# A change to a kernel

A Trainium2 kernel in raw Bass. Each change is traced through the code before it is run; then its result is given, and at the end why.

## The inputs

From the reference program:

~~~python
kernel_name = 'mk_adaln_d1_jaxref_r4_04c994'
~~~

The reference program's inputs, by name, type and shape:

~~~text
L0_attn_hidden_states: float32 [4, 512, 512]
L0_attn_Wq: float32 [512, 384]
L0_attn_Wk: float32 [512, 384]
L0_attn_Wv: float32 [512, 768]
L0_attn_Wa: float32 [512, 6]
L0_attn_Wb: float32 [512, 6]
L0_attn_Wg: float32 [512, 768]
L0_attn_Wo: float32 [768, 512]
L0_attn_conv_wq: float32 [384, 4]
L0_attn_conv_wk: float32 [384, 4]
L0_attn_conv_wv: float32 [768, 4]
L0_attn_A_log: float32 [6]
L0_attn_dt_bias: float32 [6]
L0_attn_norm_weight: float32 [128]
L0_ffn_w_gate: float32 [2048, 512]
L0_ffn_w_up: float32 [2048, 512]
L0_ffn_w_down: float32 [512, 2048]
L0_c: float32 [4, 512]
L0_wmod: float32 [512, 3072]
~~~

## The kernel

This version passes the check below. Parts that the changes do not touch are left out, as marked.

~~~python
import numpy as np
import concourse.bass as bass
from concourse import mybir
NB, SEQ, D, H, DK, DV, FF = 4, 512, 512, 6, 64, 128, 2048
NS = SEQ // 128
HEADS = [0, 2, 4, 1, 3, 5]
EPS = 1e-5
NT1 = 19
CONSTS = ["ident", "SG", "LE", "CH0", "CH1", "BO", "ON", "EP", "LL"]
def constants():
    i = np.arange(128)
    r, c = i[:, None], i[None, :]
    same = (r // 64) == (c // 64)
    m = {
        "ident": r == c,
        "SG": (r > c) & same,
        "LE": (r <= c) & same,
        "CH0": (r < 64) & (c >= 0),
        "CH1": (r >= 64) & (c >= 0),
        "BO": same,
        "ON": np.full((128, 128), 1.0 / 128),
        "EP": np.full((128, 128), EPS * DK),
# ... lines 23 to 32 left out
class Eng:
    def __init__(self, sem):
        self.sem, self.n, self.q, self.seen = sem, 0, [], {}
    def wait(self, *toks):
        for t in toks:
            if t is None:
                continue
            if isinstance(t, (list, tuple)) and t and isinstance(t[0], (list, tuple)):
                self.wait(*t)
                continue
            if not t:
                continue
            sem, v = t
            if self.seen.get(id(sem), 0) < v:
                self.seen[id(sem)] = v
                self.q.append(lambda e, sem=sem, v=v: e.wait_ge(sem, v))
    def op(self, fn, *waits, inc=True):
        self.wait(*waits)
        if not inc:
            self.q.append(fn)
            return None
        self.n += 1
        self.q.append(lambda e: fn(e).then_inc(self.sem, 1))
        return (self.sem, self.n)
    def run(self, e):
        for f in self.q:
            f(e)
class Slot:
    def __init__(self, sem):
        self.sem, self.n = sem, 0
    def start(self, eng, out, in_, *waits):
        eng.wait(*waits)
        self.n += 16
        eng.q.append(lambda e: e.dma_start(out, in_).then_inc(self.sem, 16))
        return (self.sem, self.n)
class Ring:
    def __init__(self, n):
        self.n, self.i, self.free = n, -1, [[] for _ in range(n)]
    def take(self):
        self.i = (self.i + 1) % self.n
        return self.i, self.free[self.i]
def build(nc, x, W1, cw, dtb, alog, nw, Wo, cT, wmod, wg, cst, out):
    f32, f32r = mybir.dt.float32, mybir.dt.float32r
    ALU, ACT = mybir.AluOpType, mybir.ActivationFunctionType
    names = [0]
    def at(off, shape, dt=f32):
        names[0] += 1
        n = 4
        for s in shape[1:]:
            n *= s
        assert off % 32 == 0 and off + n <= 229216, (off, n)
        return nc.alloc_sbuf_tensor_at(f"t{names[0]}", shape, dt, offset=off)
    class Map:
        def __init__(self, base):
            self.p = base
        def new(self, shape, dt=f32):
            n = 4
            for s in shape[1:]:
                n *= s
            t = at(self.p, shape, dt)
            self.p += (n + 31) // 32 * 32
            return t
    scrU = nc.dram_tensor("scrU", (16, 128, 15, 128), f32).ap()
    scrA = nc.dram_tensor("scrA", (NS, 96, 32, 32), f32).ap()
    scrP = nc.dram_tensor("scrP", (NS, 96, 32, 32), f32).ap()
    scrX = nc.dram_tensor("scrX", (16, 128, D), f32).ap()
    M = Map(16384)
    NC_ = len(CONSTS) * 128
    cs = M.new([128, NC_ + 512 + 8])
    C = {n: cs[:, i * 128:(i + 1) * 128] for i, n in enumerate(CONSTS)}
    sel = cs[0:4, NC_:NC_ + 512]
    epsc, onec = cs[:, NC_ + 512:NC_ + 513], cs[:, NC_ + 513:NC_ + 514]
    ident = C["ident"]
# ... lines 106 to 108 left out
    modT = M.new([128, 4, 4, NB])
    gnat = M.new([4, 2, D])
    g, nbeta, beta, nbg = (M.new([128, 16, H]) for _ in range(4))
    EX = M.new([128, NS, 4, 24])
    GC = M.new([128, NS, 2, NB, 3])
    mv, rs = M.new([128, 16, 2]), M.new([128, 16])
    st6 = M.new([128, 2, 6])
    kT = M.new([128, 3, NB * SEQ])
    P = M.new([128, NS, 24, 128])
    top = M.p
    A_ = Map(top)
    Hhi, Hlo = A_.new([128, 4, NB * SEQ], f32r), A_.new([128, 4, NB * SEQ], f32r)
    a_after_h = A_.p
    Wraw = [A_.new([128, 4, 128]) for _ in range(2)]
    Whi = [A_.new([128, 4, 128], f32r) for _ in range(2)]
    Wlo = [A_.new([128, 4, 128], f32r) for _ in range(2)]
    Y = [A_.new([128, SEQ]) for _ in range(2)]
    O = [A_.new([128, SEQ]) for _ in range(3)]
    Am = A_.new([128, 24, 128])
    GMT = A_.new([128, H, 128])
    EV = A_.new([128, H, 128])
# ... lines 130 to 133 left out
    S_ = Map(p_off)
    wm = [S_.new([128, 4, 512]) for _ in range(2)]
    modn = S_.new([4, 6, 512])
    X = [S_.new([128, D]) for _ in range(3)]
    XN = [S_.new([128, D]) for _ in range(2)]
    HF = [S_.new([128, 4, 128]) for _ in range(1)]
    cTt = S_.new([128, 4, 4])
    sgn = S_.new([4, 2, D])
    assert S_.p <= top
    am_off = a_after_h + 11 * 2048
    ab = at(am_off, [12, NB * SEQ])
    zt = at(am_off + 8192, [128, 16, 12])
    z2 = at(am_off + 8192 + 768, [128, 16, H])
    z3 = at(am_off + 8192 + 768 + 384, [128, 16, H])
    B_ = Map(top)
    S = B_.new([128, NB * 3, 128])
    Sg = B_.new([128, 3, 128])
    U = [B_.new([128, 15, 128]) for _ in range(2)]
# ... lines 152 to 158 left out
    XB = [B_.new([128, D]) for _ in range(2)]
    YB = [B_.new([128, D]) for _ in range(2)]
    Wot = B_.new([128, H, D])
    gaB = B_.new([128, NB, D])
    assert B_.p <= 229216, B_.p
    c0 = Map(p_off - 3 * NB * SEQ * 4)
    yacc = c0.new([128, 16, D])
    gbB = c0.new([128, NB, D])
    XC = [c0.new([128, D]) for _ in range(2)]
    xnc_off = c0.p
    XNC = [c0.new([128, D]) for _ in range(2)]
    GF = [at(xnc_off + i * 2048, [128, 512]) for i in range(2)]
    HFC = [c0.new([128, 4, 128]) for _ in range(1)]
    SI = [c0.new([128, 512]) for _ in range(2)]
    FH = [c0.new([128, 512], f32r) for _ in range(4)]
    FL = [c0.new([128, 512], f32r) for _ in range(4)]
    assert c0.p <= top, (c0.p, top)
    C_ = Map(a_after_h)
    Graw = C_.new([128, 3, 512])
    Ghi = [C_.new([128, 3, 512], f32r) for _ in range(4)]
    Glo = [C_.new([128, 3, 512], f32r) for _ in range(4)]
    assert C_.p <= 229216, C_.p
    PSt = nc.alloc_psum_tensor("ps", [128, 8, 512], f32)
    def bank(i):
        return PSt[:, i, :]
    def pair(i):
        return PSt[:, 2 * i:2 * i + 2, 0:384].rearrange("p a (m t) -> p a m t", m=3)
    def heads(t):
        return t.rearrange("p (a m) t -> p a m t", a=2)
    nsem = [0]
    def sem():
        nsem[0] += 1
        return nc.alloc_semaphore(f"s{nsem[0]}")
    PE, V, SC, G, SY = (Eng(sem()) for _ in range(5))
    def slots(n):
        return [Slot(sem()) for _ in range(n)]
    def bc(ap, axis, shape):
        return ap.unsqueeze(axis).broadcast_to(shape)
    def mm(o, l, r, start, stop, last=False, *waits):
        return PE.op(lambda e: e.matmul(o, l, r, start=start, stop=stop, skip_group_check=True), *waits, inc=last)
    def mm3(o, lh, ll, rh, rl, first, stop, last=False):
        mm(o, lh, rh, first, False)
        mm(o, ll, rh, False, False)
        return mm(o, lh, rl, False, stop, last)
    def tr(o, i, idn, last=False, *waits):
        return PE.op(lambda e: e.transpose(o, i, idn), *waits, inc=last)
    def act(o, i, f, *waits, **k):
        return SC.op(lambda e: e.activation(o, i, f, **k), *waits)
    def tt(E, o, a, b, op, *waits):
        return E.op(lambda e: e.tensor_tensor(o, a, b, op), *waits)
    def ts(E, o, a, s1, s2, o1, o2, *waits):
        if s2 is None:
            return E.op(lambda e: e.tensor_scalar(o, a, s1, None, o1), *waits)
        return E.op(lambda e: e.tensor_scalar(o, a, s1, s2, o1, o2), *waits)
    def stt(o, a, s, b, o1, o2, *waits):
        return V.op(lambda e: e.scalar_tensor_tensor(o, a, s, b, o1, o2), *waits)
    def cp(E, o, i, *waits):
        return E.op(lambda e: e.tensor_copy(o, i), *waits)
    SC.q.append(lambda e: e.preload_act_table_set("silu_and_others"))
    k_c, k_cw, k_nw, k_dt, k_al, k_cT = slots(6)
    t_cT = k_cT.start(SY, cTt[:, :, :], cT)
    t_cst = k_c.start(SY, cs[:, :], cst)
    wm_slots = slots(2)
    wm_ring = Ring(2)
    t_wm = []
    def load_mod(i):
        r, free = wm_ring.take()
        t_wm.append((r, wm_slots[r].start(SY, wm[r][:, :, :], wmod[:, :, i * 512:(i + 1) * 512], free)))
    load_mod(0)
    load_mod(1)
    t_cw = k_cw.start(SY, cwt[:, :, :], cw)
    t_nw = k_nw.start(SY, nwt[:, :], nw)
    t_dt = k_dt.start(SY, dtbt[:, :], dtb)
    t_al = k_al.start(SY, nexpA[:, :], alog)
    x_slots = slots(3)
    x_ring = Ring(3)
    def load_x(u):
        s, b = u // 4, u % 4
        r, free = x_ring.take()
        return r, x_slots[r].start(SY, X[r][:, :], x[b, s * 128:(s + 1) * 128, :], free)
    w_slots = slots(2)
    w_ring = Ring(2)
    wh_ring = Ring(2)
    def load_w(j):
        r, free = w_ring.take()
        return r, w_slots[r].start(SY, Wraw[r][:, :, :], W1[j], free)
    t_silu = act(cTt[:, :, :], cTt[:, :, :], ACT.Silu, t_cT)
    SC.q.append(lambda e: e.preload_act_table_set("natural_log_exp_and_others"))
    t_nexp0 = act(nexpA[:, :], nexpA[:, :], ACT.Exp, t_al)
    t_nexp = ts(V, nexpA[:, :], nexpA[:, :], -1.0, None, ALU.mult, None, t_nexp0)
    bfree = [[] for _ in range(8)]
    def split_w(j, ld):
        r, t = ld
        h, free = wh_ring.take()
        a = act(Whi[h][:, :, :], Wraw[r][:, :, :], ACT.Copy, t, free)
        b = tt(V, Wlo[h][:, :, :], Wraw[r][:, :, :], Whi[h][:, :, :].bitcast(f32), ALU.subtract, a, free)
        w_ring.free[r] = [b]
        return h, b
    def mod_rows(i):
        r, t = t_wm[i]
        bk = 4 + i % 2
        PE.wait(t, t_silu, bfree[bk])
        for k in range(4):
            tk = mm(bank(bk)[0:4, :], cTt[:, k, :], wm[r][:, k, :], k == 0, k == 3, k == 3)
        wm_ring.free[r] = [tk]
        if i in (1, 4):
            tm = ts(V, modn[:, i, :], bank(bk)[0:4, :], 1.0, None, ALU.add, None, tk)
        else:
            tm = cp(V, modn[:, i, :], bank(bk)[0:4, :], tk)
        bfree[bk] = [tm]
        return tm
    def mod_cols(i, dst, tm):
        PE.wait(tm, t_cst, bfree[6])
        for k in range(4):
            tk = tr(bank(6)[:, k * 4:k * 4 + 4], modn[:, i, k * 128:(k + 1) * 128], ident[0:4, 0:4], k == 3)
        t = cp(V, modT[:, dst, :, :].rearrange("p k b -> p (k b)"), bank(6)[:, 0:16], tk)
        bfree[6] = [t]
        return t
    m0, m1 = mod_rows(0), mod_rows(1)
    t_sa = mod_cols(0, 0, m0)
    t_ca = mod_cols(1, 1, m1)
    hf_free = [[], []]
    xn_free = [[], []]
    st_free = [[], []]
    def norm_to(u, src, t_src, XNs, HFs, i_sh, i_sc, t_mod, col):
        b = u % 4
        n = u % 2
        a = V.op(lambda e: e.bn_stats(st6[:, n, :], src), t_src, st_free[n])
        a = V.op(lambda e: e.bn_aggr(mv[:, u, :], st6[:, n, :]), a)
        st_free[n] = [a]
        l = act(rs[:, u:u + 1], mv[:, u, 1:2], ACT.Ln, a, bias=epsc)
        l = act(rs[:, u:u + 1], rs[:, u:u + 1], ACT.Exp, l, scale=-0.5)
        t_xn = ts(V, XNs[n][:, :], src, mv[:, u, 0:1], rs[:, u:u + 1], ALU.subtract, ALU.mult, l, xn_free[n])
        bk = 4 + n
        PE.wait(t_xn, bfree[bk])
        for k in range(4):
            tk = tr(bank(bk)[:, k * 128:(k + 1) * 128], XNs[n][:, k * 128:(k + 1) * 128], ident, k == 3)
        xn_free[n] = [tk]
        m = len(HFs) - 1 and n
        for k in range(4):
            t_h = ts(V, HFs[m][:, k, :], bank(bk)[:, k * 128:(k + 1) * 128], modT[:, i_sc, k, b:b + 1],
                     modT[:, i_sh, k, b:b + 1], ALU.mult, ALU.add, tk, t_mod, hf_free[m])
        bfree[bk] = [t_h]
        hi = act(Hhi[:, :, col:col + 128], HFs[m][:, :, :], ACT.Copy, t_h)
        lo = tt(V, Hlo[:, :, col:col + 128], HFs[m][:, :, :], Hhi[:, :, col:col + 128].bitcast(f32), ALU.subtract, hi)
        hf_free[m] = [lo]
        return t_xn, lo
    t_hn = {}
    order = [s * 4 + b for b in range(4) for s in range(4)]
    xl = [load_x(order[0]), load_x(order[1])]
    wl = [load_w(0), load_w(1)]
    for n, u in enumerate(order):
        if n + 2 < 16:
            xl.append(load_x(order[n + 2]))
        s, b = u // 4, u % 4
        r, t = xl[n]
        tx, t_hn[u] = norm_to(u, X[r][:, :], t, XN, HF, 0, 1, [t_sa, t_ca, t_cst], b * SEQ + s * 128)
        x_ring.free[r] = [tx]
    t_hb = [t_hn[12 + b] for b in range(4)]
    load_mod(2)
    load_mod(3)
    def late_mods(early):
        tms = early + [mod_rows(4), mod_rows(5)]
        t_sb, t_cb = mod_cols(3, 2, tms[1]), mod_cols(4, 3, tms[2])
        for n, i in ((0, 2), (1, 5)):
            src = modn[:, i, :]
            a = stt(gnat[:, n, :], src, -1.0, src, ALU.mult, ALU.max, tms[i - 2])
            a = ts(V, gnat[:, n, :], gnat[:, n, :], 0.25, None, ALU.max, None, a)
            c_ = ts(V, sgn[:, n, :], src, 0.0, 2.0, ALU.is_ge, ALU.mult, a)
            c_ = ts(V, sgn[:, n, :], sgn[:, n, :], -1.0, None, ALU.add, None, c_)
            t = tt(V, gnat[:, n, :], gnat[:, n, :], sgn[:, n, :], ALU.mult, c_)
        return t_sb, t_cb, t
    pr = Ring(4)
    def project(h, tw, b):
        i, free = pr.take()
        PE.wait(free, tw, t_hb[b])
        c = slice(b * SEQ, (b + 1) * SEQ)
        for k in range(4):
            t = mm3(bank(i), Whi[h][:, k, :], Wlo[h][:, k, :], Hhi[:, k, c], Hlo[:, k, c], k == 0, k == 3, k == 3)
        return i, t
    y_ring, o_ring = Ring(2), Ring(3)
    o_slots = slots(3)
    def conv(i, t, j):
        y, free = y_ring.take()
        p, yy = bank(i), Y[y]
        w = lambda n: cwt[:, j, n:n + 1]
        a = act(yy[:, :], p, ACT.Copy, t, free, t_cw, scale=w(3))
        for n in (2, 1, 0):
            d = 3 - n
            a = stt(yy[:, d:SEQ], p[:, 0:SEQ - d], w(n), yy[:, d:SEQ], ALU.mult, ALU.add, a)
        pr.free[i] = [a]
        return y, a
    t_scrU = {}
    def store_unit(o, t, tile, b):
        dst = scrU.rearrange("(s b) p j t -> b j p s t", b=4)[b, tile]
        src = O[o][:, :].rearrange("p (s t) -> p s t", s=4)
        tk = o_slots[o].start(SY, dst, src, t)
        o_ring.free[o] = [tk]
        t_scrU[(tile, b)] = tk
    def next_w(j):
        got_w = split_w(j, wl[j])
        if j + 2 < NT1:
            wl.append(load_w(j + 2))
        return got_w
    h, tw = next_w(0)
    for b in range(4):
        i, t = project(h, tw, b)
        t_ab = cp(V, ab[:, b * SEQ:(b + 1) * SEQ], bank(i)[0:12, :], t)
        pr.free[i] = [t_ab]
    wh_ring.free[h] = [t]
    t_k = {}
    SC.q.append(lambda e: e.preload_act_table_set("silu_and_others"))
    for m in range(3):
        h, tw = next_w(1 + m)
        for b in range(4):
            i, t = project(h, tw, b)
            y, a = conv(i, t, m)
            t_k[(m, b)] = act(kT[:, m, b * SEQ:(b + 1) * SEQ], Y[y][:, :], ACT.Silu, a)
            y_ring.free[y] = [t_k[(m, b)]]
        wh_ring.free[h] = [t]
        if m == 0:
            early = [mod_rows(2), mod_rows(3)]
            load_mod(4)
            load_mod(5)
    t_sb, t_cb, t_gn = late_mods(early)
    PE.wait(t_ab, t_cst, bfree[7])
    for u in range(16):
        s, b = u // 4, u % 4
        tk = tr(bank(7)[:, u * 12:u * 12 + 12], ab[:, b * SEQ + s * 128:b * SEQ + s * 128 + 128],
                ident[0:12, 0:12], u == 15)
    t_z = cp(V, zt[:, :, :].rearrange("p u c -> p (u c)"), bank(7)[:, 0:192], tk)
    bfree[7] = [t_z]
    SC.q.append(lambda e: e.preload_act_table_set("natural_log_exp_and_others"))
    sh = [128, 16, H]
# ... lines 393 to 405 left out
    for b in range(4):
        for m in range(3):
# ... lines 408 to 413 left out
            a = act(Y[yb][:, :], bank(bk), ACT.Ln, t)
            bfree[bk] = [a]
            a = act(Y[yb][:, :], Y[yb][:, :], ACT.Exp, a, scale=-0.5)
            t_kn[(m, b)] = tt(V, kT[:, m, c], kT[:, m, c], Y[yb][:, :], ALU.mult, a)
            sq_free[yb] = [t_kn[(m, b)]]
            y_ring.free[yb] = [t_kn[(m, b)]]
    t_kb = [t_kn[(2, b)] for b in range(4)]
    t_p0 = G.op(lambda e: e.memset(P[:, :, :, :], 0.0), t_hb, xn_free, hf_free, t_sb, t_cb, t_gn)
    pairs = Ring(2)
    pairs.free = [[bfree[4], bfree[5]], [bfree[6], bfree[7]]]
    def pfree(i, t):
        pairs.free[i] = [t]
    ab_ring = Ring(2)
    a_slots = [slots(4), slots(4)]
    am_free = []
    gm_free, ev_free = [], []
    t_ex = {}
    def decay_rows(s, b, GMx, Ex, free_gm, free_e):
        u = s * 4 + b
        a = tt(V, GMx[:, :, :], bc(C["SG"], 1, [128, H, 128]), bc(g[:, u, :], 2, [128, H, 128]), ALU.mult,
               t_g, free_gm)
        p, free = pairs.take()
        PE.wait(a, free)
        for par in range(2):
            t = mm(PSt[:, 4 + 2 * p + par, 0:384], C["LE"], GMx[:, 3 * par:3 * par + 3, :], True, True, par == 1)
        e = act(heads(Ex[:, :, :]), pair(2 + p), ACT.Exp, t, free_e)
        pfree(p, e)
        return t, e
    def sums(s):
        p, free = pairs.take()
        bk = bank(4 + 2 * p)
# ... lines 445 to 545 left out
        h, tw = next_w(4 + n)
# ... lines 547 to 561 left out
        wh_ring.free[h] = [t]
# ... lines 563 to 575 left out
    stores = [t_scrU[k] for k in t_scrU]
    allA = p_ready + [o_ring.free]
    t_wo = slots(1)[0].start(SY, Wot[:, :, :], Wo, allA, stores)
    u_slots, u_ring = slots(2), Ring(2)
    xb_slots, xb_ring = slots(2), Ring(2)
    PE.wait(allA)
    V.wait(allA)
    SC.wait(allA)
    G.wait(allA)
    t_s0 = V.op(lambda e: e.memset(S[:, :, :], 0.0))
    t_d0 = V.op(lambda e: e.memset(dl[:, :, :], 0.0))
    def gate_rows(n, dst):
        for b in range(NB):
            p, free = pairs.take()
            bk = bank(4 + 2 * p)
            t = mm(bk, sel[:, b * 128:(b + 1) * 128], gnat[:, n, :], True, True, True, free, t_gn)
            a = act(dst[:, b, :], bk, ACT.Copy, t)
            pfree(p, a)
        return a
# ... lines 595 to 601 left out
    def load_u(u):
        r, free = u_ring.take()
        return r, u_slots[r].start(SY, U[r][:, :, :], scrU[u], allA, stores, free)
# ... lines 605 to 610 left out
        col = slice(b * SEQ + s * 128, b * SEQ + s * 128 + 128)
# ... lines 612 to 615 left out
        p, free = pairs.take()
# ... lines 617 to 621 left out
        n_, free = r2["Kd"].take()
# ... lines 623 to 628 left out
        p, free = pairs.take()
# ... lines 630 to 632 left out
        n_, free = r2["Vb"].take()
# ... lines 634 to 641 left out
        p, free = pairs.take()
# ... lines 643 to 650 left out
        n_, free = r2["QgT"].take()
        o["QgT"] = n_
        act(QgT[n_][:, :, :].rearrange("p m t -> p (m t)"), bank(4 + 2 * p)[:, 0:384], ACT.Copy, t, free)
        n_, free = r2["WT"].take()
# ... lines 655 to 658 left out
        p, free = pairs.take()
# ... lines 660 to 668 left out
        p, free = pairs.take()
# ... lines 670 to 673 left out
        n_, free = r2["PAT"].take()
# ... lines 675 to 741 left out
    x1_slots, x1_ring = slots(2), Ring(2)
    xbl = {}
    def load_xb(u):
        s, b = u // 4, u % 4
        r, free = xb_ring.take()
        xbl[u] = (r, xb_slots[r].start(SY, XB[r][:, :], x[b, s * 128:(s + 1) * 128, :], allA, free))
    load_xb(0)
    load_xb(1)
    t_x1 = {}
    ho = lambda t: t[:, :, :].rearrange("p (a m) t -> p a (m t)", a=2)
    def post(u):
        nonlocal ofree, o2_free, q2_free, oz_free, rr_free
        s, b = u // 4, u % 4
        o = got[u]
        r = o["r"]
        op = PSt[:, 2:4, 0:384]
        a = act(ho(O2), op, ACT.Square, o["t_o"], o2_free)
        q = tt(G, Q2[:, :, :], U[r][:, 0:3, :], U[r][:, 0:3, :], ALU.mult, o["t_u"], q2_free)
        p, free = pairs.take()
        PE.wait(free, a, q)
        for par in range(2):
            mm(PSt[:, 4 + 2 * p + par, 0:384], C["ON"], O2[:, 3 * par:3 * par + 3, :], True, False)
        for par in range(2):
            w = slice(64 * par, 64 * par + 64)
            t = mm(PSt[:, 4 + 2 * p + par, 0:384], C["EP"][w, :], Q2[w, :, :], False, True, par == 1)
        o2_free, q2_free = [t], [t]
        a = act(ho(R), PSt[:, 4 + 2 * p:6 + 2 * p, 0:384], ACT.Ln, t, rr_free)
        pfree(p, a)
        a = act(R[:, :, :], R[:, :, :], ACT.Exp, a, scale=-0.5)
        a = tt(V, ho(OZ), op, ho(R), ALU.mult, a, oz_free)
        ofree = [a]
        rr_free = [a]
        a = tt(G, OZ[:, :, :], OZ[:, :, :], U[r][:, 9:15, :], ALU.mult, a)
        u_ring.free[r] = [a, o["t_o"], t]
        if u + 2 < 16:
            ul.append(load_u(u + 2))
        yield
        p, free = pairs.take()
        PE.wait(free, a, t_wo)
        for h_ in range(6):
            t = mm(bank(4 + 2 * p), OZ[:, h_, :], Wot[:, h_, :], h_ == 0, h_ == 5, h_ == 5)
        oz_free = [t]
        xr, t_x = xbl[u]
        k, free = x1_ring.take()
        a = tt(V, YB[k][:, :], bank(4 + 2 * p), gaB[:, b, :], ALU.mult, t, t_ga, free)
        pfree(p, a)
        a = tt(G, YB[k][:, :], YB[k][:, :], XB[xr][:, :], ALU.add, a, t_x)
        xb_ring.free[xr] = [a]
        t_x1[u] = x1_slots[k].start(SY, scrX[u], YB[k][:, :], a)
        x1_ring.free[k] = [t_x1[u]]
        if u + 2 < 16:
            load_xb(u + 2)
        yield
    def weave(*gens):
        gens = [g_ for g_ in gens if g_ is not None]
        while gens:
            for g_ in list(gens):
                if next(g_, "end") == "end":
                    gens.remove(g_)
    weave(prep(0))
    for u in range(16):
        weave(rec(u), prep(u + 1) if u < 15 else None)
        weave(post(u))
    allB = [(E_.sem, E_.n) for E_ in (PE, V, SC, G)] + [x1_ring.free, xb_ring.free, u_ring.free]
    for E_ in (PE, V, SC, G, SY):
        E_.wait(allB)
    hf_free[:] = [[], []]
    xn_free[:] = [[], []]
    bfree[:] = [[] for _ in range(8)]
    pairs.free = [[], []]
    t_gb = gate_rows(1, gbB)
    bfree[4], bfree[6] = pairs.free[0], pairs.free[1]
    xc_slots, xc_ring = slots(2), Ring(2)
    def load_xc(u, *w):
        r, free = xc_ring.take()
        return r, xc_slots[r].start(SY, XC[r][:, :], scrX[u], t_x1[u], free, *w)
    graw_slot = slots(1)[0]
    graw_free = []
    gw = Ring(4)
    def load_ff(j):
        nonlocal graw_free
        t = graw_slot.start(SY, Graw[:, :, :], wg[j], graw_free)
        r, free = gw.take()
        a = act(Ghi[r][:, :, :], Graw[:, :, :], ACT.Copy, t, free)
        b_ = tt(V, Glo[r][:, :, :], Graw[:, :, :], Ghi[r][:, :, :].bitcast(f32), ALU.subtract, a, free)
        graw_free = [b_]
        return r, b_
    orderc = [s * 4 + b for b in range(4) for s in range(4)]
    xl = [load_xc(orderc[0]), load_xc(orderc[1])]
    fw = {0: load_ff(0), 1: load_ff(1)}
    t_hc = {}
    done_n = 0
    def norm_batch(b):
        for s in range(4):
            u = s * 4 + b
            n = b * 4 + s
            if n >= 2:
                xl.append(load_xc(u))
            r, t = xl[n]
            tx, t_hc[u] = norm_to(u, XC[r][:, :], t, XNC, HFC, 2, 3, [t_sb, t_cb], b * SEQ + s * 128)
            xc_ring.free[r] = [tx]
    SC.q.append(lambda e: e.preload_act_table_set("natural_log_exp_and_others"))
    for b in range(4):
        norm_batch(b)
    SC.q.append(lambda e: e.preload_act_table_set("silu_and_others"))
    gub = Ring(4)
    yb = Ring(4)
    yb.free = [[bfree[4]], [bfree[5]], [bfree[6]], [bfree[7]]]
    si_ring, gf_ring, f_ring = Ring(2), Ring(2), Ring(4)
    xo_slots = slots(2)
    t_y = {}
    outs = []
    NG = 8
    for q in range(NG):
        for b in range(4):
            if b == 2 and q + 1 < NG:
                pass
            c = slice(b * SEQ, (b + 1) * SEQ)
            fs = []
            for jj in range(2):
                j = 2 * q + jj
                w, tw = fw[j]
                i1, free1 = gub.take()
                i2, free2 = gub.take()
                PE.wait(free1, free2, tw, t_hc[12 + b])
                for n, i in ((0, i1), (1, i2)):
                    for k in range(4):
                        kk = slice(k * 128, (k + 1) * 128)
                        t = mm3(bank(i), Ghi[w][:, n, kk], Glo[w][:, n, kk], Hhi[:, k, c], Hlo[:, k, c], k == 0,
                                k == 3, k == 3)
                    if n == 0:
                        z, free = si_ring.take()
                        t_si = act(SI[z][:, :], bank(i), ACT.Silu, t, free)
                        gub.free[i] = [t_si]
                f, free = gf_ring.take()
                a = tt(V, GF[f][:, :], bank(i2), SI[z][:, :], ALU.mult, t, t_si, free)
                gub.free[i2] = [a]
                si_ring.free[z] = [a]
                k, free = f_ring.take()
                hi = act(FH[k][:, :], GF[f][:, :], ACT.Copy, a, free)
                lo = tt(V, FL[k][:, :], GF[f][:, :], FH[k][:, :].bitcast(f32), ALU.subtract, hi, free)
                gf_ring.free[f] = [lo]
                fs.append((k, w, lo))
            for s in range(4):
                u = s * 4 + b
                i, free = yb.take()
                PE.wait(free, fs[0][2], fs[1][2])
                for n, (k, w, _) in enumerate(fs):
                    tk = slice(s * 128, (s + 1) * 128)
                    t = mm3(bank(4 + i), FH[k][:, tk], FL[k][:, tk], Ghi[w][:, 2, :], Glo[w][:, 2, :], n == 0, n == 1,
                            n == 1)
                if q == 0:
                    t_y[u] = cp(V, yacc[:, u, :], bank(4 + i), t)
                else:
                    t_y[u] = tt(V, yacc[:, u, :], bank(4 + i), yacc[:, u, :], ALU.add, t, t_y[u])
                yb.free[i] = [t_y[u]]
                if q == NG - 1:
                    r, t_x = load_xc(u)
                    a = tt(G, yacc[:, u, :], yacc[:, u, :], gbB[:, b, :], ALU.mult, t_y[u], t_gb)
                    a = tt(G, yacc[:, u, :], yacc[:, u, :], XC[r][:, :], ALU.add, a, t_x)
                    xc_ring.free[r] = [a]
                    outs.append(xo_slots[0] if 0 else Slot(sem()))
                    outs[-1] = outs[-1].start(SC, out[b, s * 128:(s + 1) * 128, :], yacc[:, u, :], a)
            for k, w, _ in fs:
                f_ring.free[k] = [t]
        for k, w, _ in fs:
            gw.free[w] = [t]
        if q == 0:
            fw[2], fw[3] = load_ff(2), load_ff(3)
        if 2 * q + 5 < 16:
            fw[2 * q + 4], fw[2 * q + 5] = load_ff(2 * q + 4), load_ff(2 * q + 5)
    SY.wait(outs)
    with nc.Block() as block:
        @block.sync
        def _(e):
            SY.run(e)
        @block.tensor
        def _(e):
            PE.run(e)
        @block.vector
        def _(e):
            V.run(e)
        @block.scalar
        def _(e):
            SC.run(e)
        @block.gpsimd
        def _(e):
            G.run(e)
def tiles(w, n):
    return np.ascontiguousarray(w.reshape(4, 128, n, 128).transpose(2, 1, 0, 3))
def kernel(**inputs):
# ... lines 933 to 935 left out
    A = lambda n: v["L0_attn_" + n]
# ... lines 937 to 946 left out
    down = v["L0_ffn_w_down"].T.reshape(16, 128, 1, D)
# ... lines 948 to 962 left out
    h = {k: nc.dram_tensor("in_" + k, a.shape, mybir.dt.from_np(a.dtype), kind="ExternalInput").ap()
         for k, a in arrays.items()}
    out = nc.dram_tensor("out", (NB, SEQ, D), mybir.dt.float32, kind="ExternalOutput").ap()
# ... lines 966 to 970 left out
~~~

## The check

Each version is built for the chip and then run in the instruction-level simulator with its race detector on. The run must end, and the outputs must be finite and agree with the reference within bounds. A version can fail by a data race, a semaphore race, a deadlock, NaN or inf, wrong values, a read of memory that it has not written, or a refusal by the build. The simulator fills memory that was never written with NaN and refuses most reads of bytes that still belong to an earlier tile. The race detector takes semaphore waits and drains, with what follows from them, as order. Queue order serves between TensorE's matmuls and transposes, except in the row-tile case below; on another engine it does not order a compute instruction's write after an earlier compute instruction's read, whatever the distance. It also counts as data races, when nothing orders them, two engines on one PSUM bank and 32-partition quadrant, reads included; two matmuls from different row tiles of one tiling mode into one bank and quadrant; and two Pool instructions in which different Q7 cores both read or both write the same 16 partitions, the cores being counted from each operand's start partition. A wait on an engine's compute instruction covers its earlier compute instructions. Most reads of SBUF or PSUM bytes last written under another tensor's name are refused, padding included.

## Change 1, to the kernel above

~~~diff
--- before.py
+++ after.py
@@ -136,10 +136,13 @@
     modn = S_.new([4, 6, 512])
     X = [S_.new([128, D]) for _ in range(3)]
     XN = [S_.new([128, D]) for _ in range(2)]
-    HF = [S_.new([128, 4, 128]) for _ in range(1)]
+    HF = [S_.new([128, 4, 128]) for _ in range(2)]
     cTt = S_.new([128, 4, 4])
     sgn = S_.new([4, 2, D])
     assert S_.p <= top
+    w_off = a_after_h + 11 * 2048 + 24 * 512
+    Wearly = [at(w_off + i * 2048, [128, 4, 128], f32r) for i in range(4)]
+    WH, WL = Whi + Wearly[0:2], Wlo + Wearly[2:4]
     am_off = a_after_h + 11 * 2048
     ab = at(am_off, [12, NB * SEQ])
     zt = at(am_off + 8192, [128, 16, 12])
@@ -165,19 +168,23 @@
     yacc = c0.new([128, 16, D])
     gbB = c0.new([128, NB, D])
     XC = [c0.new([128, D]) for _ in range(2)]
-    xnc_off = c0.p
     XNC = [c0.new([128, D]) for _ in range(2)]
-    GF = [at(xnc_off + i * 2048, [128, 512]) for i in range(2)]
-    HFC = [c0.new([128, 4, 128]) for _ in range(1)]
+    hfc_off = c0.p
+    HFC = [c0.new([128, 4, 128]) for _ in range(2)]
+    XC += [at(hfc_off + i * 2048, [128, D]) for i in range(2)]
     SI = [c0.new([128, 512]) for _ in range(2)]
+    XF = [at(c0.p + i * 2048, [128, D]) for i in range(4)]
     FH = [c0.new([128, 512], f32r) for _ in range(4)]
     FL = [c0.new([128, 512], f32r) for _ in range(4)]
     assert c0.p <= top, (c0.p, top)
-    C_ = Map(a_after_h)
+    GF = at(a_after_h, [128, 512])
+    C_ = Map(229216 - 9 * 6144)
+    assert a_after_h + 2048 <= C_.p
+    Gb = [C_.new([128, 3, 512], f32r) for _ in range(5)]
+    assert C_.p >= B_.p, (C_.p, B_.p)
     Graw = C_.new([128, 3, 512])
-    Ghi = [C_.new([128, 3, 512], f32r) for _ in range(4)]
-    Glo = [C_.new([128, 3, 512], f32r) for _ in range(4)]
-    assert C_.p <= 229216, C_.p
+    Gb += [C_.new([128, 3, 512], f32r) for _ in range(3)]
+    Ghi, Glo = [Gb[5], Gb[7], Gb[0], Gb[2]], [Gb[6], Gb[4], Gb[1], Gb[3]]
     PSt = nc.alloc_psum_tensor("ps", [128, 8, 512], f32)
     def bank(i):
         return PSt[:, i, :]
@@ -215,9 +222,18 @@
     def cp(E, o, i, *waits):
         return E.op(lambda e: e.tensor_copy(o, i), *waits)
     SC.q.append(lambda e: e.preload_act_table_set("silu_and_others"))
-    k_c, k_cw, k_nw, k_dt, k_al, k_cT = slots(6)
+    k_c, k_cw, k_nw, k_dt, k_al, k_cT, k_id = slots(7)
+    x_slots = slots(3)
+    x_ring = Ring(3)
+    def load_x(u):
+        s, b = u // 4, u % 4
+        r, free = x_ring.take()
+        return r, x_slots[r].start(SY, X[r][:, :], x[b, s * 128:(s + 1) * 128, :], free)
+    order = [s * 4 + b for b in range(4) for s in range(4)]
+    xl = [load_x(order[0]), load_x(order[1])]
+    t_id = k_id.start(SY, cs[:, 0:128], cst[:, 0:128])
+    t_ep = k_c.start(SY, cs[:, NC_ + 512:NC_ + 520], cst[:, NC_ + 512:NC_ + 520])
     t_cT = k_cT.start(SY, cTt[:, :, :], cT)
-    t_cst = k_c.start(SY, cs[:, :], cst)
     wm_slots = slots(2)
     wm_ring = Ring(2)
     t_wm = []
@@ -226,19 +242,15 @@
         t_wm.append((r, wm_slots[r].start(SY, wm[r][:, :, :], wmod[:, :, i * 512:(i + 1) * 512], free)))
     load_mod(0)
     load_mod(1)
+    t_cst = Slot(sem()).start(SY, cs[:, 128:NC_ + 512], cst[:, 128:NC_ + 512])
+    xl.append(load_x(order[2]))
     t_cw = k_cw.start(SY, cwt[:, :, :], cw)
     t_nw = k_nw.start(SY, nwt[:, :], nw)
     t_dt = k_dt.start(SY, dtbt[:, :], dtb)
     t_al = k_al.start(SY, nexpA[:, :], alog)
-    x_slots = slots(3)
-    x_ring = Ring(3)
-    def load_x(u):
-        s, b = u // 4, u % 4
-        r, free = x_ring.take()
-        return r, x_slots[r].start(SY, X[r][:, :], x[b, s * 128:(s + 1) * 128, :], free)
     w_slots = slots(2)
     w_ring = Ring(2)
-    wh_ring = Ring(2)
+    wh_ring = Ring(4)
     def load_w(j):
         r, free = w_ring.take()
         return r, w_slots[r].start(SY, Wraw[r][:, :, :], W1[j], free)
@@ -250,13 +262,13 @@
     def split_w(j, ld):
         r, t = ld
         h, free = wh_ring.take()
-        a = act(Whi[h][:, :, :], Wraw[r][:, :, :], ACT.Copy, t, free)
-        b = tt(V, Wlo[h][:, :, :], Wraw[r][:, :, :], Whi[h][:, :, :].bitcast(f32), ALU.subtract, a, free)
+        a = act(WH[h][:, :, :], Wraw[r][:, :, :], ACT.Copy, t, free)
+        b = tt(V, WL[h][:, :, :], Wraw[r][:, :, :], WH[h][:, :, :].bitcast(f32), ALU.subtract, a, free)
         w_ring.free[r] = [b]
         return h, b
     def mod_rows(i):
         r, t = t_wm[i]
-        bk = 4 + i % 2
+        bk = 6 + i % 2
         PE.wait(t, t_silu, bfree[bk])
         for k in range(4):
             tk = mm(bank(bk)[0:4, :], cTt[:, k, :], wm[r][:, k, :], k == 0, k == 3, k == 3)
@@ -268,53 +280,85 @@
         bfree[bk] = [tm]
         return tm
     def mod_cols(i, dst, tm):
-        PE.wait(tm, t_cst, bfree[6])
+        PE.wait(tm, t_id, bfree[6])
         for k in range(4):
             tk = tr(bank(6)[:, k * 4:k * 4 + 4], modn[:, i, k * 128:(k + 1) * 128], ident[0:4, 0:4], k == 3)
         t = cp(V, modT[:, dst, :, :].rearrange("p k b -> p (k b)"), bank(6)[:, 0:16], tk)
         bfree[6] = [t]
         return t
-    m0, m1 = mod_rows(0), mod_rows(1)
-    t_sa = mod_cols(0, 0, m0)
-    t_ca = mod_cols(1, 1, m1)
     hf_free = [[], []]
     xn_free = [[], []]
     st_free = [[], []]
-    def norm_to(u, src, t_src, XNs, HFs, i_sh, i_sc, t_mod, col):
-        b = u % 4
+    def rstd(u, src, t_src):
         n = u % 2
         a = V.op(lambda e: e.bn_stats(st6[:, n, :], src), t_src, st_free[n])
         a = V.op(lambda e: e.bn_aggr(mv[:, u, :], st6[:, n, :]), a)
         st_free[n] = [a]
         l = act(rs[:, u:u + 1], mv[:, u, 1:2], ACT.Ln, a, bias=epsc)
-        l = act(rs[:, u:u + 1], rs[:, u:u + 1], ACT.Exp, l, scale=-0.5)
-        t_xn = ts(V, XNs[n][:, :], src, mv[:, u, 0:1], rs[:, u:u + 1], ALU.subtract, ALU.mult, l, xn_free[n])
-        bk = 4 + n
-        PE.wait(t_xn, bfree[bk])
-        for k in range(4):
-            tk = tr(bank(bk)[:, k * 128:(k + 1) * 128], XNs[n][:, k * 128:(k + 1) * 128], ident, k == 3)
-        xn_free[n] = [tk]
-        m = len(HFs) - 1 and n
-        for k in range(4):
-            t_h = ts(V, HFs[m][:, k, :], bank(bk)[:, k * 128:(k + 1) * 128], modT[:, i_sc, k, b:b + 1],
-                     modT[:, i_sh, k, b:b + 1], ALU.mult, ALU.add, tk, t_mod, hf_free[m])
-        bfree[bk] = [t_h]
-        hi = act(Hhi[:, :, col:col + 128], HFs[m][:, :, :], ACT.Copy, t_h)
-        lo = tt(V, Hlo[:, :, col:col + 128], HFs[m][:, :, :], Hhi[:, :, col:col + 128].bitcast(f32), ALU.subtract, hi)
-        hf_free[m] = [lo]
-        return t_xn, lo
+        return act(rs[:, u:u + 1], rs[:, u:u + 1], ACT.Exp, l, scale=-0.5)
+    def norms(us, src, stats, XNs, HFs, i_sh, i_sc, t_mod, ring, base, res):
+        N, st = len(us), {}
+        for n in range(N + 3):
+            if n >= 3:
+                u, o = us[n - 3], st[n - 3]
+                c = (u % 4) * SEQ + (u // 4) * 128
+                lo = tt(G, Hlo[:, :, c:c + 128], HFs[o["m"]][:, :, :], Hhi[:, :, c:c + 128].bitcast(f32),
+                        ALU.subtract, o["hi"])
+                hf_free[o["m"]] = [lo]
+                res[u] = lo
+            if n >= 2 and n - 2 < N:
+                u, o = us[n - 2], st[n - 2]
+                b, m = u % 4, n % 2
+                c = b * SEQ + (u // 4) * 128
+                hs = []
+                for k in range(4):
+                    i_, o_ = bank(o["bk"])[:, k * 128:(k + 1) * 128], HFs[m][:, k, :]
+                    s1, s2 = modT[:, i_sc, k, b:b + 1], modT[:, i_sh, k, b:b + 1]
+                    if n % 2:
+                        hs.append(ts(V, o_, i_, s1, s2, ALU.mult, ALU.add, o["tk"], t_mod, hf_free[m]))
+                    else:
+                        hs.append(act(o_, i_, ACT.Identity, o["tk"], t_mod, hf_free[m], scale=s1, bias=s2))
+                ring.free[o["r"]] = [hs[3]]
+                o["hi"] = act(Hhi[:, :, c:c + 128], HFs[m][:, :, :], ACT.Copy, hs[3])
+                o["m"] = m
+            if n >= 1 and n - 1 < N:
+                u, o = us[n - 1], st[n - 1]
+                m = n % 2
+                t_xn = ts(V, XNs[m][:, :], o["x"], mv[:, u, 0:1], rs[:, u:u + 1], ALU.subtract, ALU.mult, o["l"],
+                          xn_free[m])
+                o["rd"].append(t_xn)
+                o["r"], free = ring.take()
+                o["bk"] = base + o["r"]
+                PE.wait(t_xn, free, t_id)
+                for k in range(4):
+                    tk = tr(bank(o["bk"])[:, k * 128:(k + 1) * 128], XNs[m][:, k * 128:(k + 1) * 128], ident, k == 3)
+                xn_free[m] = [tk]
+                o["tk"] = tk
+            if n < N:
+                xt, t, rd = src(n)
+                st[n] = {"x": xt, "l": rstd(us[n], xt, [t, t_ep]) if stats else t, "rd": rd}
+            yield
+    wl = [load_w(0), load_w(1)]
+    def src_x(n):
+        r, t = xl[n]
+        rd = []
+        x_ring.free[r] = rd
+        return X[r][:, :], t, rd
     t_hn = {}
-    order = [s * 4 + b for b in range(4) for s in range(4)]
-    xl = [load_x(order[0]), load_x(order[1])]
-    wl = [load_w(0), load_w(1)]
-    for n, u in enumerate(order):
-        if n + 2 < 16:
-            xl.append(load_x(order[n + 2]))
-        s, b = u // 4, u % 4
-        r, t = xl[n]
-        tx, t_hn[u] = norm_to(u, X[r][:, :], t, XN, HF, 0, 1, [t_sa, t_ca, t_cst], b * SEQ + s * 128)
-        x_ring.free[r] = [tx]
-    t_hb = [t_hn[12 + b] for b in range(4)]
+    n_ring = Ring(2)
+    t_m = []
+    def norm_x():
+        for n, _ in enumerate(norms(order, src_x, True, XN, HF, 0, 1, t_m, n_ring, 4, t_hn)):
+            if 3 <= n + 2 < 16:
+                xl.append(load_x(order[n + 2]))
+            yield
+    nrm = norm_x()
+    next(nrm)
+    next(nrm)
+    m0, m1 = mod_rows(0), mod_rows(1)
+    t_m += [mod_cols(0, 0, m0), mod_cols(1, 1, m1)]
+    for _ in range(5):
+        next(nrm)
     load_mod(2)
     load_mod(3)
     def late_mods(early):
@@ -331,16 +375,16 @@
     pr = Ring(4)
     def project(h, tw, b):
         i, free = pr.take()
-        PE.wait(free, tw, t_hb[b])
+        PE.wait(free, tw, t_hn[12 + b])
         c = slice(b * SEQ, (b + 1) * SEQ)
         for k in range(4):
-            t = mm3(bank(i), Whi[h][:, k, :], Wlo[h][:, k, :], Hhi[:, k, c], Hlo[:, k, c], k == 0, k == 3, k == 3)
+            t = mm3(bank(i), WH[h][:, k, :], WL[h][:, k, :], Hhi[:, k, c], Hlo[:, k, c], k == 0, k == 3, k == 3)
         return i, t
     y_ring, o_ring = Ring(2), Ring(3)
     o_slots = slots(3)
-    def conv(i, t, j):
-        y, free = y_ring.take()
-        p, yy = bank(i), Y[y]
+    def conv(i, t, j, dst=None):
+        y, free = y_ring.take() if dst is None else (None, [])
+        p, yy = bank(i), Y[y] if dst is None else dst
         w = lambda n: cwt[:, j, n:n + 1]
         a = act(yy[:, :], p, ACT.Copy, t, free, t_cw, scale=w(3))
         for n in (2, 1, 0):
@@ -360,28 +404,32 @@
         if j + 2 < NT1:
             wl.append(load_w(j + 2))
         return got_w
-    h, tw = next_w(0)
+    hw = [next_w(j) for j in range(4)]
+    t_k = {}
     for b in range(4):
-        i, t = project(h, tw, b)
-        t_ab = cp(V, ab[:, b * SEQ:(b + 1) * SEQ], bank(i)[0:12, :], t)
-        pr.free[i] = [t_ab]
-    wh_ring.free[h] = [t]
-    t_k = {}
-    SC.q.append(lambda e: e.preload_act_table_set("silu_and_others"))
-    for m in range(3):
-        h, tw = next_w(1 + m)
-        for b in range(4):
+        for m in range(4):
+            h, tw = hw[m]
             i, t = project(h, tw, b)
-            y, a = conv(i, t, m)
-            t_k[(m, b)] = act(kT[:, m, b * SEQ:(b + 1) * SEQ], Y[y][:, :], ACT.Silu, a)
-            y_ring.free[y] = [t_k[(m, b)]]
-        wh_ring.free[h] = [t]
-        if m == 0:
+            if m == 0:
+                t_ab = cp(V, ab[:, b * SEQ:(b + 1) * SEQ], bank(i)[0:12, :], t)
+                pr.free[i] = [t_ab]
+            else:
+                _, t_k[(m - 1, b)] = conv(i, t, m - 1, kT[:, m - 1, b * SEQ:(b + 1) * SEQ])
+            next(nrm, None)
+        if b == 1:
             early = [mod_rows(2), mod_rows(3)]
             load_mod(4)
             load_mod(5)
+    wh_ring = Ring(2)
+    wh_ring.free = [[t], [t]]
+    gm_free, ev_free, ab_free = [t], [t], [t]
+    SC.q.append(lambda e: e.preload_act_table_set("silu_and_others"))
+    for b in range(4):
+        for m in range(3):
+            c = kT[:, m, b * SEQ:(b + 1) * SEQ]
+            t_k[(m, b)] = act(c, c, ACT.Silu, t_k[(m, b)])
     t_sb, t_cb, t_gn = late_mods(early)
-    PE.wait(t_ab, t_cst, bfree[7])
+    PE.wait(t_ab, t_id, t_cst, bfree[7])
     for u in range(16):
         s, b = u // 4, u % 4
         tk = tr(bank(7)[:, u * 12:u * 12 + 12], ab[:, b * SEQ + s * 128:b * SEQ + s * 128 + 128],
@@ -418,15 +466,15 @@
             sq_free[yb] = [t_kn[(m, b)]]
             y_ring.free[yb] = [t_kn[(m, b)]]
     t_kb = [t_kn[(2, b)] for b in range(4)]
-    t_p0 = G.op(lambda e: e.memset(P[:, :, :, :], 0.0), t_hb, xn_free, hf_free, t_sb, t_cb, t_gn)
+    t_p0 = G.op(lambda e: e.memset(P[:, :, :, :], 0.0), list(t_hn.values()), xn_free, hf_free, t_sb, t_cb, t_gn)
     pairs = Ring(2)
-    pairs.free = [[bfree[4], bfree[5]], [bfree[6], bfree[7]]]
+    pairs.free = [[bfree[4], bfree[5], n_ring.free], [bfree[6], bfree[7]]]
     def pfree(i, t):
         pairs.free[i] = [t]
     ab_ring = Ring(2)
     a_slots = [slots(4), slots(4)]
+    ab_ring.free = [ab_free, ab_free]
     am_free = []
-    gm_free, ev_free = [], []
     t_ex = {}
     def decay_rows(s, b, GMx, Ex, free_gm, free_e):
         u = s * 4 + b
@@ -787,11 +835,26 @@
         pfree(p, a)
         a = tt(G, YB[k][:, :], YB[k][:, :], XB[xr][:, :], ALU.add, a, t_x)
         xb_ring.free[xr] = [a]
+        t_r = rstd(u, YB[k][:, :], [a])
         t_x1[u] = x1_slots[k].start(SY, scrX[u], YB[k][:, :], a)
-        x1_ring.free[k] = [t_x1[u]]
+        x1_ring.free[k] = [t_x1[u], t_r]
         if u + 2 < 16:
             load_xb(u + 2)
         yield
+    graw_slot = slots(1)[0]
+    graw_free = []
+    gw = Ring(4)
+    def split_ff(r, t):
+        nonlocal graw_free
+        a = act(Ghi[r][:, :, :], Graw[:, :, :], ACT.Copy, t, gw.free[r])
+        b_ = tt(V, Glo[r][:, :, :], Graw[:, :, :], Ghi[r][:, :, :].bitcast(f32), ALU.subtract, a, gw.free[r])
+        graw_free = [b_]
+        return b_
+    def load_ff(j):
+        t = graw_slot.start(SY, Graw[:, :, :], wg[j], graw_free)
+        r, free = gw.take()
+        return r, split_ff(r, t)
+    fw = {}
     def weave(*gens):
         gens = [g_ for g_ in gens if g_ is not None]
         while gens:
@@ -802,114 +865,132 @@
     for u in range(16):
         weave(rec(u), prep(u + 1) if u < 15 else None)
         weave(post(u))
+        if u == 0:
+            t_graw = graw_slot.start(SY, Graw[:, :, :], wg[0], allA, stores)
+        if u == 1:
+            fw[0] = (gw.take()[0], split_ff(0, t_graw))
+            fw[1] = (gw.take()[0], graw_slot.start(SY, Graw[:, :, :], wg[1], graw_free))
     allB = [(E_.sem, E_.n) for E_ in (PE, V, SC, G)] + [x1_ring.free, xb_ring.free, u_ring.free]
     for E_ in (PE, V, SC, G, SY):
         E_.wait(allB)
+    SC.q.append(lambda e: e.preload_act_table_set("silu_and_others"))
     hf_free[:] = [[], []]
     xn_free[:] = [[], []]
-    bfree[:] = [[] for _ in range(8)]
     pairs.free = [[], []]
-    t_gb = gate_rows(1, gbB)
-    bfree[4], bfree[6] = pairs.free[0], pairs.free[1]
-    xc_slots, xc_ring = slots(2), Ring(2)
+    xf_slots, xc_slots, xc_ring = slots(4), slots(4), Ring(4)
     def load_xc(u, *w):
         r, free = xc_ring.take()
         return r, xc_slots[r].start(SY, XC[r][:, :], scrX[u], t_x1[u], free, *w)
-    graw_slot = slots(1)[0]
-    graw_free = []
-    gw = Ring(4)
-    def load_ff(j):
-        nonlocal graw_free
-        t = graw_slot.start(SY, Graw[:, :, :], wg[j], graw_free)
-        r, free = gw.take()
-        a = act(Ghi[r][:, :, :], Graw[:, :, :], ACT.Copy, t, free)
-        b_ = tt(V, Glo[r][:, :, :], Graw[:, :, :], Ghi[r][:, :, :].bitcast(f32), ALU.subtract, a, free)
-        graw_free = [b_]
-        return r, b_
-    orderc = [s * 4 + b for b in range(4) for s in range(4)]
-    xl = [load_xc(orderc[0]), load_xc(orderc[1])]
-    fw = {0: load_ff(0), 1: load_ff(1)}
+    xf = [xf_slots[s].start(SY, XF[s][:, :], scrX[s * 4], t_x1[s * 4]) for s in range(4)]
+    xl = {}
     t_hc = {}
-    done_n = 0
-    def norm_batch(b):
+    f_first = []
+    def src_c(n):
+        rd = []
+        if n < 4:
+            f_first.append(rd)
+            return XF[n][:, :], xf[n], rd
+        r, t = xl[n]
+        xc_ring.free[r] = rd
+        return XC[r][:, :], t, rd
+    def norm_c():
+        xc_ring.n = 2
+        for n, _ in enumerate(norms(order, src_c, False, XNC, HFC, 2, 3, [t_sb, t_cb], Ring(1), 7, t_hc)):
+            if 4 <= n + 1 < 16:
+                xl[n + 1] = load_xc(order[n + 1])
+            yield
+    nrm = norm_c()
+    for _ in range(7):
+        next(nrm)
+    t_gb = gate_rows(1, gbB)
+    fw[1] = (1, split_ff(1, fw[1][1]))
+    gub = Ring(4)
+    yb = Ring(3)
+    yb.free = [[pairs.free[0]], [], [pairs.free[1]]]
+    si_ring, f_ring = Ring(2), Ring(4)
+    f_ring.free = [list(r_) for r_ in f_first]
+    gf_free = []
+    t_y = {}
+    outs = []
+    xo = {}
+    NG = 8
+    def gate_up(q, b, step):
+        nonlocal gf_free
+        c = slice(b * SEQ, (b + 1) * SEQ)
+        fs = []
+        for jj in range(2):
+            w, tw = fw[2 * q + jj]
+            i1, free1 = gub.take()
+            i2, free2 = gub.take()
+            PE.wait(free1, free2, tw, t_hc[12 + b])
+            for n, i in ((0, i1), (1, i2)):
+                for k in range(4):
+                    kk = slice(k * 128, (k + 1) * 128)
+                    t = mm3(bank(i), Ghi[w][:, n, kk], Glo[w][:, n, kk], Hhi[:, k, c], Hlo[:, k, c], k == 0,
+                            k == 3, k == 3)
+                if n == 0:
+                    z, free = si_ring.take()
+                    t_si = act(SI[z][:, :], bank(i), ACT.Silu, t, free)
+                    gub.free[i] = [t_si]
+            a = tt(V, GF[:, :], bank(i2), SI[z][:, :], ALU.mult, t, t_si, gf_free)
+            gub.free[i2] = [a]
+            si_ring.free[z] = [a]
+            k, free = f_ring.take()
+            hi = act(FH[k][:, :], GF[:, :], ACT.Copy, a, free)
+            lo = tt(V, FL[k][:, :], GF[:, :], FH[k][:, :].bitcast(f32), ALU.subtract, hi, free)
+            gf_free = [lo]
+            fs.append((k, w, lo))
+            step()
+        return fs
+    def down(q, b, fs, step):
         for s in range(4):
             u = s * 4 + b
-            n = b * 4 + s
-            if n >= 2:
-                xl.append(load_xc(u))
-            r, t = xl[n]
-            tx, t_hc[u] = norm_to(u, XC[r][:, :], t, XNC, HFC, 2, 3, [t_sb, t_cb], b * SEQ + s * 128)
-            xc_ring.free[r] = [tx]
-    SC.q.append(lambda e: e.preload_act_table_set("natural_log_exp_and_others"))
-    for b in range(4):
-        norm_batch(b)
-    SC.q.append(lambda e: e.preload_act_table_set("silu_and_others"))
-    gub = Ring(4)
-    yb = Ring(4)
-    yb.free = [[bfree[4]], [bfree[5]], [bfree[6]], [bfree[7]]]
-    si_ring, gf_ring, f_ring = Ring(2), Ring(2), Ring(4)
-    xo_slots = slots(2)
-    t_y = {}
-    outs = []
-    NG = 8
+            i, free = yb.take()
+            PE.wait(free, fs[0][2], fs[1][2])
+            for n, (k, w, _) in enumerate(fs):
+                tk = slice(s * 128, (s + 1) * 128)
+                t = mm3(bank(4 + i), FH[k][:, tk], FL[k][:, tk], Ghi[w][:, 2, :], Glo[w][:, 2, :], n == 0, n == 1,
+                        n == 1)
+            if q == 0:
+                t_y[u] = cp(V, yacc[:, u, :], bank(4 + i), t)
+            else:
+                t_y[u] = tt(V, yacc[:, u, :], bank(4 + i), yacc[:, u, :], ALU.add, t, t_y[u])
+            yb.free[i] = [t_y[u]]
+            if q == NG - 1:
+                r, t_x = xo[u]
+                a = tt(G, yacc[:, u, :], yacc[:, u, :], gbB[:, b, :], ALU.mult, t_y[u], t_gb)
+                a = tt(G, yacc[:, u, :], yacc[:, u, :], XC[r][:, :], ALU.add, a, t_x)
+                xc_ring.free[r] = [a]
+                outs.append(Slot(sem()).start(SY, out[b, s * 128:(s + 1) * 128, :], yacc[:, u, :], a))
+            step()
+        for k, w, _ in fs:
+            f_ring.free[k] = [t]
+        if b == 3:
+            for k, w, _ in fs:
+                gw.free[w] = [t]
+    pend = None
     for q in range(NG):
         for b in range(4):
-            if b == 2 and q + 1 < NG:
-                pass
-            c = slice(b * SEQ, (b + 1) * SEQ)
-            fs = []
-            for jj in range(2):
-                j = 2 * q + jj
-                w, tw = fw[j]
-                i1, free1 = gub.take()
-                i2, free2 = gub.take()
-                PE.wait(free1, free2, tw, t_hc[12 + b])
-                for n, i in ((0, i1), (1, i2)):
-                    for k in range(4):
-                        kk = slice(k * 128, (k + 1) * 128)
-                        t = mm3(bank(i), Ghi[w][:, n, kk], Glo[w][:, n, kk], Hhi[:, k, c], Hlo[:, k, c], k == 0,
-                                k == 3, k == 3)
-                    if n == 0:
-                        z, free = si_ring.take()
-                        t_si = act(SI[z][:, :], bank(i), ACT.Silu, t, free)
-                        gub.free[i] = [t_si]
-                f, free = gf_ring.take()
-                a = tt(V, GF[f][:, :], bank(i2), SI[z][:, :], ALU.mult, t, t_si, free)
-                gub.free[i2] = [a]
-                si_ring.free[z] = [a]
-                k, free = f_ring.take()
-                hi = act(FH[k][:, :], GF[f][:, :], ACT.Copy, a, free)
-                lo = tt(V, FL[k][:, :], GF[f][:, :], FH[k][:, :].bitcast(f32), ALU.subtract, hi, free)
-                gf_ring.free[f] = [lo]
-                fs.append((k, w, lo))
-            for s in range(4):
-                u = s * 4 + b
-                i, free = yb.take()
-                PE.wait(free, fs[0][2], fs[1][2])
-                for n, (k, w, _) in enumerate(fs):
-                    tk = slice(s * 128, (s + 1) * 128)
-                    t = mm3(bank(4 + i), FH[k][:, tk], FL[k][:, tk], Ghi[w][:, 2, :], Glo[w][:, 2, :], n == 0, n == 1,
-                            n == 1)
-                if q == 0:
-                    t_y[u] = cp(V, yacc[:, u, :], bank(4 + i), t)
-                else:
-                    t_y[u] = tt(V, yacc[:, u, :], bank(4 + i), yacc[:, u, :], ALU.add, t, t_y[u])
-                yb.free[i] = [t_y[u]]
-                if q == NG - 1:
-                    r, t_x = load_xc(u)
-                    a = tt(G, yacc[:, u, :], yacc[:, u, :], gbB[:, b, :], ALU.mult, t_y[u], t_gb)
-                    a = tt(G, yacc[:, u, :], yacc[:, u, :], XC[r][:, :], ALU.add, a, t_x)
-                    xc_ring.free[r] = [a]
-                    outs.append(xo_slots[0] if 0 else Slot(sem()))
-                    outs[-1] = outs[-1].start(SC, out[b, s * 128:(s + 1) * 128, :], yacc[:, u, :], a)
-            for k, w, _ in fs:
-                f_ring.free[k] = [t]
-        for k, w, _ in fs:
-            gw.free[w] = [t]
-        if q == 0:
-            fw[2], fw[3] = load_ff(2), load_ff(3)
-        if 2 * q + 5 < 16:
-            fw[2 * q + 4], fw[2 * q + 5] = load_ff(2 * q + 4), load_ff(2 * q + 5)
+            if q == 0 and b:
+                while 12 + b not in t_hc:
+                    next(nrm)
+            fs = gate_up(q, b, (lambda: (next(nrm, None), next(nrm, None))) if (q, b) == (0, 0) else (lambda: None))
+            if pend is not None:
+                down(*pend, (lambda: next(nrm, None)) if q == 0 else (lambda: None))
+            pend = (q, b, fs)
+            if q == NG - 1:
+                for s in range(4):
+                    xo[s * 4 + b] = load_xc(s * 4 + b)
+            if b == 1 and q + 1 < NG:
+                for j in (2 * q + 2, 2 * q + 3):
+                    fw[j] = load_ff(j)
+            if q == 0 and b == 3:
+                for _ in nrm:
+                    pass
+                yb.n, yb.i = 4, 2
+                yb.free.append([t_hc[15]])
+                xc_ring.n, xc_ring.free = 4, xc_ring.free[0:2] + [[t_hc[15]], [t_hc[15]]]
+    down(*pend, lambda: None)
     SY.wait(outs)
     with nc.Block() as block:
         @block.sync
~~~

### Trace

1. Hunks in order.
- Layout A: `HF` gets two tiles. `Wearly` is four 2048-byte f32r tiles at `w_off`, joined into `WH`/`WL`.
- Layout C: `HFC` two tiles, `XC[2:4]` over `HFC`, `XF` over `FH`, one `GF` at `a_after_h`, `Gb` tiles ending at 229216.
- Constant load split into `t_id`, `t_ep`, `t_cst`; x loads moved first.
- `wh_ring` becomes 4 slots, later 2. `mod_rows` moves to banks 6/7.
- `norm_to` becomes `rstd` plus the generator `norms`, with `Hlo` on Pool.
- Projection runs batch by batch; `conv` writes `kT`; Silu is in place.
- `post` gains `rstd`; `Graw` is loaded in phase B.
- FFN is pipelined by `gate_up`/`down`, with `yb` of 3 then 4 banks.

2. Space. The `S_` tiles sum to 16384+12288+6144+4096+4096+64+4096 = 47168 bytes, against 49152 for `P`. `c0`: 32768+8192+4096+4096+4096+4096+8192+8192 = 73728, which is `kT` 24576 plus `P` 49152 exactly, so `c0.p <= top` holds if `p_off` is the start of `P` (its line is left out). Nine 6144-byte tiles from 229216-55296 end at 229216. The asserts `a_after_h + 2048 <= C_.p` and `C_.p >= B_.p` need tile sizes that are left out; the printed lines cannot settle them.

3. `Wearly`. The A tiles before `Am` take 11·2048 bytes and `Am` 12288, so `w_off` is the start of `GMT`; 8192 bytes cover `GMT`, `EV` and 2048 more. `ab`, `zt`, `z2`, `z3` end 9728 bytes into `Am`, so they are clear of it. Does a later user overwrite weights still being read? `gm_free, ev_free, ab_free = [t], [t], [t]` holds the last projection matmul, and `ab_ring.free = [ab_free, ab_free]`. The two-slot `wh_ring` starts free at `[t]` as well. Closed for the printed users.

4. Constants. `ident` readers wait `t_id`. `epsc` is read by Ln, which waits for the statistics, which waited `[t, t_ep]`. Who orders VectorE's read of `C["SG"]` after `t_cst`? `PE.wait(t_ab, t_id, t_cst, bfree[7])` precedes the transposes, `t_z` waits for those, and `t_g` comes later from `t_z` through left-out lines. The three DMAs together cover all columns 0 to NC_+520.

5. `norms`, phase A. Trip 0: statistics of item 0. Trip 1: `XN[1]`, transposes into bank 4, statistics of item 1. Trip 2: item 0 to `HF[0]` by ScalarE, item 1 to bank 5. Trip 3: Pool writes item 0's `Hlo`; item 1 goes to `HF[1]` by VectorE. `HF[0]` is rewritten at trip 4 with `hf_free[0]` set at trip 3. The last trip, 18, writes item 15's `Hlo`. Banks are released by `ring.free[o["r"]] = [hs[3]]`, which covers the three earlier reads on the same engine. Pool reads SBUF only, all from partition 0, so its PSUM ban is respected.

6. X ring. Is `rd` still empty when the slot is reloaded? After trip 1 `order[3]` takes slot 0, whose list already got item 0's `t_xn` in trip 1. After trip 13 `order[15]` takes slot 0; item 12's `t_xn` was appended in trip 13. Each reload has its wait.

7. Is `t_hn[12 + b]` present in time? Seven trips (0 to 6) precede projection; item 3, which is u=12, finishes in trip 6. Batch 1 needs item 7, trip 10, after four more. Batches 2 and 3 need trips 14 and 18, after eight and twelve. `t_m` is extended in place before trip 2, its first user. The Pool token follows `hi`, so both halves are ordered before PE.

8. Banks 4/5 after the norms. `bfree[4]` is now empty, and the `kT` normalisation's matmuls (partly left out) may use it. PE already waited `t_hn[15]`, which follows every `hs` read of both banks. `pairs.free[0]` also includes `n_ring.free`. `mod_rows` and `mod_cols` share bank 6 through `bfree[6]`. No unordered bank pair results.

9. `conv` into `kT`: the ScalarE copy is followed by three in-place VectorE steps, each waiting on the one before, then Silu on the same bytes waits for the token. Reads shifted by d come from PSUM, not from `kT`. The table switch to Silu comes after the last Ln/Exp of the generator, since 7+16 calls exceed 19 trips.

10. `rstd` in `post`: it reads `YB` after Pool's add, and `x1_ring.free[k] = [t_x1[u], t_r]` guards the reuse. Table set is still log/exp. `mv` and `rs` columns were last read in phase A, before `allA`.

11. Early `Graw`. It is issued after `post(0)`, with `allA` and `stores`; the sync queue has by then also waited phase-B engine tokens for `load_u(2)`. `split_ff(0)` writes `Gb[5]`, `Gb[6]`, above `B_.p` by the assert. The second load waits `graw_free`. `Gb[7]`, `Gb[4]` are written after `allB`.

12. `norms`, phase C. `XF[s]` holds `scrX[s*4]`, matching items 0 to 3. `xl[4]` is loaded after trip 3 and read in trip 4; `xl[6]` reuses slot 0 after trip 5, when item 4's `t_xn` is in its list. Could `XC[2]` overwrite a live `HFC[0]`? `xc_ring.n = 2` until the drain; then both new slots wait `t_hc[15]`. `FH` writes wait `f_first`, filled by trip 4. Bank 7 joins `yb` with `[t_hc[15]]`; `gate_rows` uses banks 4 and 6, whose tokens seed `yb`.

13. FFN. `f_ring`: gate 0 takes 0,1; gate 1 takes 2,3; `down` 0 frees 0,1; gate 2 takes them. `gw`: `down(0,3)` runs at q=1, b=0 and frees slots 0,1; j=4,5 load at q=1, b=1. A middle trip, q=4, repeats this with j=10,11. At q=7 each b loads four `XC` slots after the preceding `down` released them. `GF` has one tile, guarded by `gf_free = [lo]`, and `lo` follows ScalarE's read.

14. Deadlock: every wait names a token emitted earlier in the Python order, so no cycle forms. Each DMA slot has its own semaphore and is restarted only after its data was consumed, so increments do not mix.

15. Weighing. No fault follows from the printed lines. The riskiest access is `XC[2:4]` over `HFC`, closed by `xc_ring.n = 2` and the `[t_hc[15]]` entries. Remaining doubt lies in left-out sizes behind the two new asserts and in the unprinted A tile under `Wearly[3]`. The forecast is a pass.

Verdict before the run: it passes the check (chance of passing: 80 in 100).

### Result

The version passed the check.

## Why change 1 passed

A near version failed with a data race:

~~~text
PsumBankConflict: PSUM bank conflict (core 0): Activation READ(ps) and the earlier DVE READ(ps) both use PSUM bank 4, partitions 0-31, and nothing orders them: the earlier instruction is DVE instruction #12 and engine Activation is only synchronized with DVE instructions through #10.
[cut]
~~~

From that version to this one:

~~~diff
--- before.py
+++ after.py
@@ -315,10 +315,10 @@
                     i_, o_ = bank(o["bk"])[:, k * 128:(k + 1) * 128], HFs[m][:, k, :]
                     s1, s2 = modT[:, i_sc, k, b:b + 1], modT[:, i_sh, k, b:b + 1]
-                    if k < 2:
+                    if n % 2:
                         hs.append(ts(V, o_, i_, s1, s2, ALU.mult, ALU.add, o["tk"], t_mod, hf_free[m]))
                     else:
                         hs.append(act(o_, i_, ACT.Identity, o["tk"], t_mod, hf_free[m], scale=s1, bias=s2))
-                ring.free[o["r"]] = [hs[1], hs[3]]
-                o["hi"] = act(Hhi[:, :, c:c + 128], HFs[m][:, :, :], ACT.Copy, hs[1], hs[3])
+                ring.free[o["r"]] = [hs[3]]
+                o["hi"] = act(Hhi[:, :, c:c + 128], HFs[m][:, :, :], ACT.Copy, hs[3])
                 o["m"] = m
             if n >= 1 and n - 1 < N:
~~~

The easiest place to break is the modulation step in `norms`, which this change splits between VectorE and ScalarE while reading transposed data from PSUM. The deciding rule is the check's: two engines on one PSUM bank and 32-partition quadrant need an order, reads included. The Trainium skill's PSUM page agrees, and reports that ScalarE-read with VectorE-read collides on trn2.

The protecting line is `if n % 2:`. It gives all four slices of an item to one engine. At trip 2 ScalarE reads item 0 in bank 4; at trip 3 VectorE reads item 1 in bank 5. When a bank changes hands, `ring.free[o["r"]] = [hs[3]]` makes PE wait for the old reader, and the new one waits `o["tk"]`. In phase C `Ring(1)` with base 7 puts every item in bank 7, and the same chain orders alternate engines.

The near version had `if k < 2:`, so VectorE read slices 0 and 1 and ScalarE slices 2 and 3 of the same bank. Both waited only `o["tk"]`, `t_mod` and `hf_free[m]`, none of which orders one engine's reads after the other's. Its message names Activation READ after DVE READ on bank 4, with synchronization only through #10 and the earlier read at #12; the pair is likely item 0's slices. Releasing with `[hs[1], hs[3]]` protected PE's next write, not the two readers.

The trace in hindsight. The forecast was right. Step 5 decided it: item 0 goes to ScalarE from bank 4, item 1 to VectorE from bank 5, and `[hs[3]]` covers reads "on the same engine". It used that only for bank release and never asked whether two engines read one bank together, and step 15 ranked `XC[2:4]` as the riskiest access instead.

Step 13 is false in "At q=7 each b loads four `XC` slots after the preceding `down` released them": that holds for b = 1, 2, 3. At b = 0 slots 0 and 1 wait their `rd` lists and slots 2 and 3 wait `[t_hc[15]]`.

Steps 2, 3, 4 and 8 leaned on left-out lines. The build settles the two new layout asserts, and the run raised nothing over `Wearly[3]`.

To carry over. When elementwise work on one PSUM tile is split between VectorE and ScalarE, check that the two never read one bank and quadrant without an order; splitting by whole banks, with the release and refill chain between them, keeps it here, while splitting by columns does not.
